# A change to a kernel

A Trainium2 kernel in raw Bass. Each change is traced through the code before it is run; then its result is given, and at the end why.

## The inputs

From the reference program:

~~~python
kernel_name = 'mk_adj_resnorm_d2_adj_r2_625ab3'
~~~

The reference program's inputs, by name, type and shape:

~~~text
x: float32 [8, 1024, 256]
adj: float32 [8, 1024, 1024]
L0_gnn_W1: float32 [512, 256]
L0_gnn_b1: float32 [512]
L0_gnn_gamma: float32 [512]
L0_gnn_beta: float32 [512]
L0_gnn_W2: float32 [256, 512]
L0_gnn_b2: float32 [256]
L1_gnn_W: float32 [256, 512]
~~~

## The kernel

This version passes the check below. Parts that the changes do not touch are left out, as marked.

~~~python
from contextlib import ExitStack
import concourse.bass as bass
from concourse import mybir
F32 = mybir.dt.float32
F32R = mybir.dt.float32r
BF16 = mybir.dt.bfloat16
ALU = mybir.AluOpType
ACT = mybir.ActivationFunctionType
P = 128
NORM_EPS = 1e-5
DEG_EPS = 1e-6
TINY = 1.1754944e-38
PRODUCT_BANKS = {
    "S1": (0, 1, 2, 3, 4, 5, 7, 6),
    "S2": (2, 3, 4, 5),
    "P": (0, 1, 0, 1, 0, 1, 0, 1),
    "M": (2, 3, 2, 3, 2, 3, 2, 3),
    "Q": (4, 5, 4, 5, 4, 5, 4, 5),
    "S3": (0, 1, 2, 3, 4, 5, 0, 1),
    "S4": (2, 3, 4, 5, 0, 1, 2, 3),
    "V": (4, 5, 0, 1, 4, 5, 0, 1),
    "L": (2, 3, 4, 5, 0, 1, 2, 3),
}
SPLIT = 4096.0
ROUND_DOWN = 1.0 - 0.5 / SPLIT
TRANSPOSE_BANKS = (6, 7)
N_BANKS = 8
SECOND_CHUNK = {0: (0, 1, 2, 3), 1: (4, 5), 2: (6, 7)}
LAG_T = 2
LAG_Q = 3
H_SLOTS = 3
DN_LAG = 3
FIRST_DN = 2
def graph_net(nc, x, adj, W1, b1, gamma, beta, W2, b2, WL, out):
    B, C, D = x.shape
    DH = W1.shape[0]
    NT = C // P
    ND = D // P
    NH = DH // P
    CH = 512
    NCH = C // CH
    assert NCH == 2 and NT == 8 and ND == 2 and NH == 4
    Q = 32
    NB = P // Q
    RB = C // NB
    assert RB == Q * NT
    DP = D + 2
    YP = 2 * D + 1
    BETWEEN = {1: ("gamma",), NT - 3: ("W1", "W1"), NT - 2: ("W2", "W2"), NT - 1: ("WL", "WL")}
    N_SIDE = TRANSPOSE_BANKS[0]
    set_of = {}
    def add_set(name, part):
        tb = TRANSPOSE_BANKS[0 if name == "bW2" else len(set_of) % 2]
        set_of[name, part] = tb, sum(other == tb for other, _ in set_of.values())
# ... lines 55 to 61 left out
    add_set("bW2", 0)
    setup_fills = [0] * N_SIDE + [sum(other == tb for other, _ in set_of.values()) for tb in TRANSPOSE_BANKS]
    setup_empties = [1] * N_SIDE + setup_fills[N_SIDE:]
    IN_B = 16 * NB
    OUT_0, OUT_B = 16 * (NT // 2), 16 * NB * (NT // 2)
# ... lines 67 to 69 left out
    def add_job(stage, tile):
        if stage in PRODUCT_BANKS:
            bank = PRODUCT_BANKS[stage][tile]
        else:
            bank = TRANSPOSE_BANKS[turn[0] % 2]
            turn[0] += 1
        bank_of[stage, tile] = bank
        nth[stage, tile] = fills[bank]
        fills[bank] += 1
# ... lines 79 to 102 left out
    with ctx:
        at = [(nc.sbuf_base + 63) // 64 * 64]
        def place(name, shape, dt, offset=None):
            n = 4 if dt != BF16 else 2
            for d in shape[1:]:
                n *= d
            if offset is None:
                offset = at[0]
                at[0] += (n + 63) // 64 * 64
            return nc.alloc_sbuf_tensor_at(name, shape, dt, offset=offset), offset, offset + (n + 63) // 64 * 64
        raw, raw_at, _ = place("raw", [P, NT, C], F32)
        H, _, _ = place("H", [P, NT, C], F32R)
# ... lines 115 to 119 left out
        m_lo, _, _ = place("m_lo", [P, NT, D], F32R)
        x_in, _, _ = place("x_in", [P, NT, D], F32)
        xres, _, _ = place("xres", [P, NT, D], F32)
        w_row, _, _ = place("w_row", [P, C], F32)
        W1_high, _, _ = place("W1_high", [P, ND, DH], F32R)
# ... lines 125 to 127 left out
        WLT, _, _ = place("WLT", [P, ND, 2 * D], F32)
        b1_row, _, _ = place("b1_row", [P, DH], F32)
        b2_row, _, _ = place("b2_row", [P, D], F32)
        bW2_row, _, _ = place("bW2_row", [P, D], F32)
        q_f32, q_at, _ = place("q_f32", [P, 2, D], F32)
# ... lines 133 to 137 left out
        z_cross, _, nxt = place("z_cross", [P, ND, C], F32R, nxt)
        hrow, _, nxt = place("hrow", [P, H_SLOTS, DH], F32, nxt)
        xnT, _, nxt = place("xnT", [P, NH, P], F32, nxt)
        assert nxt <= raw_at + 4 * NT * C
        adjB, _, _ = place("adjB", [P, NT, NB, RB], F32, raw_at)
        yv, _, nxt = place("yv", [P, NT, YP], F32, HT_at)
        o_f32, _, nxt = place("o_f32", [P, 2, D], F32, nxt)
        unread_V, _, _ = place("unread_V", [P, C], F32, nxt)
        unread, _, _ = place("unread", [P, C], BF16, q_at)
        W1n, _, nxt = place("W1n", [P, NH, D], F32, m_hi_at)
        W2n, _, nxt = place("W2n", [P, ND, DH], F32, nxt)
        WLn, _, nxt = place("WLn", [P, ND, 2 * D], F32, nxt)
        beta_row, _, nxt = place("beta_row", [P, DH], F32, nxt)
        bW2_wide, _, nxt = place("bW2_wide", [P, ND, P], F32, nxt)
        gamma_n, _, _ = place("gamma_n", [P, P], F32, nxt)
        def col(n):
            return small[:, n, :]
        (dn, dn_pos, dn_safe, dn_inv, rDn, be_safe, rBe, deg_safe, rdeg, std_h, rstd_h, std_1, rstd_1,
         std_o, rstd_o, gb, rDn_main, rDn_cross, shift_h) = (col(n) for n in (*range(16), 18, 19, 20))
        gamma_c, bW2_c, eps_c = gb[:, 0:NH], gb[:, NH:NH + ND], small[:, 16, 0:1]
        stats, _, _ = place("stats", [P, NT, 6], F32)
        mv, _, _ = place("mv", [P, 3, NT, 2], F32)
        assert NT >= 2 * NH and at[0] <= nc.sbuf_usable_end, (at[0], nc.sbuf_usable_end)
        psum = ctx.enter_context(nc.psum_tensor("bank", [P, N_BANKS, 512], F32))
        banks = [psum[:, n, :] for n in range(N_BANKS)]
        def sem(name):
            return ctx.enter_context(nc.semaphore(name))
        bank_full = [sem(f"bank_full{n}") for n in range(N_BANKS)]
        bank_empty = [sem(f"bank_empty{n}") for n in range(N_BANKS)]
        raw_loaded = [sem(f"raw_loaded{n}") for n in range(NT // 2)]
        adjB_loaded = [sem(f"adjB_loaded{n}") for n in range(NT)]
        first_rows_loaded = [sem(f"first_rows_loaded{n}") for n in range(NT)]
        first_x_loaded = [sem(f"first_x_loaded{n}") for n in range(NT // 2)]
        adjT_ready, first_x_hi = (sem(n) for n in ("adjT_ready", "first_x_hi"))
        x_loaded, w_loaded, W2_loaded, W1_loaded, WL_loaded, gamma_loaded, beta_loaded, bias_loaded, table_loaded = (
            sem(n) for n in ("x_loaded", "w_loaded", "W2_loaded", "W1_loaded", "WL_loaded",
                              "gamma_loaded", "beta_loaded", "bias_loaded",
                              "table_loaded"))
        ident_zero, ident_ready, eps_ready, ones_ready, x_split, x_hi_done, xb_part, xb_ready = (
            sem(n) for n in ("ident_zero", "ident_ready", "eps_ready", "ones_ready", "x_split", "x_hi_done",
                             "xb_part", "xb_ready"))
        q_hi_done, q_split, y_ones = (sem(n) for n in ("q_hi_done", "q_split", "y_ones"))
        H_ready, HT_ready, dn_ready, rDn_part, rDn_ready = (
            sem(n) for n in ("H_ready", "HT_ready", "dn_ready", "rDn_part", "rDn_ready"))
        be_done, rBe_ready, m_hi_done = (sem(n) for n in ("be_done", "rBe_ready", "m_hi_done"))
        relu_done = sem("relu_done")
        z_high_done, z_high_scaled, z_cross_done, shift_done = (
            sem(n) for n in ("z_high_done", "z_high_scaled", "z_cross_done", "shift_done"))
        W1_high_done, W1_cross_done = sem("W1_high_done"), sem("W1_cross_done")
        deg_done, rdeg_done, o_done, sum_done = (sem(n) for n in ("deg_done", "rdeg_done", "o_done", "sum_done"))
        norms = ("h", "1", "o")
        stats_done = sem("stats_done")
        var_done = {n: sem(f"var_done_{n}") for n in norms}
        std_done = {n: sem(f"std_done_{n}") for n in norms}
        rstd_done = {n: sem(f"rstd_done_{n}") for n in norms}
        normed = {n: sem(f"normed_{n}") for n in norms}
        W2T_scaled, bW2_summed, bW2_wide_done = sem("W2T_scaled"), sem("bW2_summed"), sem("bW2_wide_done")
        out_stored = sem("out_stored")
        def bank(stage, tile):
            return banks[bank_of[stage, tile]]
        def full(stage, tile, b):
            n = bank_of[stage, tile]
            return bank_full[n], b * fills[n] + (setup_fills[n] + nth[stage, tile] + 1)
        def emptied(stage, tile, b):
            n = bank_of[stage, tile]
            return bank_empty[n], b * fills[n] + (setup_empties[n] + nth[stage, tile] + 1)
        def free(stage, tile, b):
            n = bank_of[stage, tile]
            return bank_empty[n], b * fills[n] + (setup_empties[n] + nth[stage, tile])
        def set_full(name, part):
            tb, turn = set_of[name, part]
            return bank_full[tb], turn + 1
        def set_empty(name, part):
            tb, turn = set_of[name, part]
            return bank_empty[tb], turn + 1
        def set_bank(name, part):
            return banks[set_of[name, part][0]]
        def fills_bank(ins, stage, tile):
            ins.then_inc(bank_full[bank_of[stage, tile]], 1)
        def empties_bank(ins, stage, tile):
            ins.then_inc(bank_empty[bank_of[stage, tile]], 1)
        def over_graphs(eng, graph):
            with eng.Fori(0, B - 1) as b:
                graph(b, True)
            graph(B - 1, False)
        def store_run(queue, t, a):
            n = a * RB + t * Q
            queue.dma_start(out[B - 1, n:n + Q, :], xres[a * Q:(a + 1) * Q, t, :]).then_inc(out_stored, 16)
        block = ctx.enter_context(nc.Block())
        @block.sync
        def _(sp):
            def load_graph(b):
                for j in range(NT // 2):
                    for a in range(NB):
                        sp.dma_start(raw[a * Q:(a + 1) * Q, 2 * j:2 * j + 2, :],
                                     adj[b, a * RB + 2 * j * Q:a * RB + (2 * j + 2) * Q, :]
                                     .rearrange("(t r) e -> r t e", r=Q)).then_inc(raw_loaded[j], 16)
            def load_first_rows(t):
                sp.dma_start(raw[:, t, :], adj[0, t * P:(t + 1) * P, :]).then_inc(first_rows_loaded[t], 16)
            def load_first_x(j):
                sp.dma_start(x_in[:, 2 * j:2 * j + 2, :],
                             x[0, 2 * j * P:(2 * j + 2) * P, :].rearrange("(t p) d -> p t d", p=P))\
                  .then_inc(first_x_loaded[j], 16)
            def load_adjB(b, t):
                rows = adj[b, :, :].rearrange("(k t r) e -> t r k e", k=NB, t=NT)
                for a in range(NB):
                    sp.dma_start(adjB[a * Q:(a + 1) * Q, t, :, :], rows[t, :, :, a * RB:(a + 1) * RB])\
                      .then_inc(adjB_loaded[t], 16)
            def load_x(b):
                for a in range(NB):
                    sp.dma_start(x_in[a * Q:(a + 1) * Q, :, :],
                                 x[b, a * RB:(a + 1) * RB, :].rearrange("(t r) d -> r t d", r=Q)).then_inc(x_loaded, 16)
            def load_w(b):
                sp.dma_start(w_row[:, :], adj[b, 0, :].partition_broadcast(P)).then_inc(w_loaded, 16)
            load_first_rows(0)
            load_first_rows(1)
            load_first_x(1)
            load_first_rows(2)
            load_first_rows(3)
            load_first_x(2)
            load_first_rows(4)
            load_w(0)
            load_first_rows(5)
            load_first_x(3)
            load_first_rows(6)
            sp.dma_start(W1n[:, :, :], W1.rearrange("(t p) d -> p t d", p=P)).then_inc(W1_loaded, 16)
            load_first_rows(7)
            sp.dma_start(W2n[:, :, :], W2.rearrange("(t p) d -> p t d", p=P)).then_inc(W2_loaded, 16)
            sp.dma_start(beta_row[:, :], beta.partition_broadcast(P)).then_inc(beta_loaded, 16)
            sp.dma_start(WLn[:, :, :], WL.rearrange("(t p) d -> p t d", p=P)).then_inc(WL_loaded, 16)
            sp.dma_start(b1_row[:, :], b1.partition_broadcast(P)).then_inc(bias_loaded, 16)
            sp.dma_start(b2_row[:, :], b2.partition_broadcast(P)).then_inc(bias_loaded, 16)
            def graph(b, more, first):
                if more:
                    sp.wait_ge(dn_ready, b * NT + NT)
                    load_w(b + 1)
                    sp.wait_ge(xb_ready, b * NT + NT)
                    sp.wait_ge(x_split, b * NT + NT)
                    load_x(b + 1)
                    sp.wait_ge(*full("Q", NT - 1, b))
                    load_graph(b + 1)
                    for t in range(NT):
                        sp.wait_ge(H_ready, (b + 1) * NT + t + 1)
                        sp.wait_ge(dn_ready, (b + 1) * NT + t + 1)
                        load_adjB(b + 1, t)
                for j in range(NT // 2 if more else NT // 2 - 1):
                    sp.wait_ge(normed["o"], b * NT + 2 * j + 2)
                    if first:
                        sp.dma_start(out[b, 2 * j * P:(2 * j + 2) * P, :].rearrange("(t p) d -> p t d", p=P),
                                     xres[:, 2 * j:2 * j + 2, :]).then_inc(out_stored, 16)
                    else:
                        for a in range(NB):
                            sp.dma_start(out[b, a * RB + 2 * j * Q:a * RB + (2 * j + 2) * Q, :]
                                         .rearrange("(t r) d -> r t d", r=Q),
                                         xres[a * Q:(a + 1) * Q, 2 * j:2 * j + 2, :]).then_inc(out_stored, 16)
            graph(0, True, True)
            with sp.Fori(1, B - 1) as b:
                graph(b, True, False)
            graph(B - 1, False, False)
            for t in (NT - 2, NT - 1):
                sp.wait_ge(normed["o"], (B - 1) * NT + t + 1)
                for a in range(NB // 2):
                    store_run(sp, t, a)
            sp.wait_ge(out_stored, OUT_0 + OUT_B * (B - 2) + 16 * NB * (NT // 2 + 1))
        @block.gpsimd
        def _(pool):
            nc.gpsimd.memset(ident[:, :], 0.0).then_inc(ident_zero, 1)
            nc.gpsimd.memset(x_hi[:, :, D:DP].bitcast(F32), 1.0).then_inc(ones_ready, 1)
            nc.gpsimd.memset(eps_c, NORM_EPS).then_inc(eps_ready, 1)
            pool.wait_ge(ident_zero, 1)
            nc.gpsimd.affine_select(out=ident[:, :], in_=ident[:, :], compare_op=ALU.not_equal, fill=1.0,
                                    base=0, pattern=[[-1, P]], channel_multiplier=1).then_inc(ident_ready, 1)
            def split_x(b):
                pool.wait_ge(x_hi_done, b)
                for t in range(NT):
                    nc.gpsimd.tensor_tensor(x_lo[:, t, :], x_in[:, t, :], x_hi[:, t, 0:D].bitcast(F32), ALU.subtract)\
                      .then_inc(x_split, 1)
            for j in range(NT // 2):
                pool.wait_ge(first_x_loaded[j], 16)
            pool.wait_ge(bias_loaded, 16 * 2)
            pool.wait_ge(rDn_ready, 2)
            def residual(b):
                for t in range(NT):
                    nc.gpsimd.tensor_tensor(xres[:, t, :], x_in[:, t, :], x_in[:, t, :], ALU.add).then_inc(xb_part, 1)
                for t in range(NT):
                    pool.wait_ge(xb_part, b * NT + t + 1)
                    nc.gpsimd.tensor_tensor(xres[:, t, :], xres[:, t, :], b2_row[:, :], ALU.add).then_inc(xb_ready, 1)
            residual(0)
            def graph(b, more):
                for d in range(ND):
                    pool.wait_ge(*emptied("S2", ND + d, b))
                    nc.gpsimd.tensor_tensor(z_cross[:, d, CH:2 * CH], z_high[:, d, CH:2 * CH].bitcast(F32),
                                            z_low[:, d, CH:2 * CH].bitcast(F32), ALU.subtract).then_inc(z_cross_done, 1)
                for i in range(NT):
                    pool.wait_ge(q_hi_done, b * NT + i + 1)
                    nc.gpsimd.tensor_tensor(x_lo[:, i, :], q_f32[:, i % 2, :], x_hi[:, i, 0:D].bitcast(F32),
                                            ALU.subtract).then_inc(q_split, 1)
                if more:
                    split_x(b + 1)
                    pool.wait_ge(out_stored, b * OUT_B + OUT_0)
                    residual(b + 1)
            over_graphs(pool, graph)
        @block.scalar
        def _(act):
            act.dma_start(x_in[:, 0:2, :], x[0, 0:2 * P, :].rearrange("(t p) d -> p t d", p=P))\
               .then_inc(first_x_loaded[0], 16)
            act.dma_start(gamma_n[0:NH, :], gamma.rearrange("(k p) -> k p", p=P)).then_inc(gamma_loaded, 16)
            act.wait_ge(eps_ready, 1)
            nc.scalar.activation(small[:, 17, 0:1], eps_c, ACT.Sqrt).then_inc(table_loaded, 1)
            def split_x_hi(b):
                act.wait_ge(x_loaded, b * IN_B)
                nc.scalar.activation(x_hi[:, :, 0:D], x_in[:, :, :], ACT.Copy).then_inc(x_hi_done, 1)
            def split_first_x_hi(j):
                act.wait_ge(first_x_loaded[j], 16)
                nc.scalar.activation(x_hi[:, 2 * j:2 * j + 2, 0:D], x_in[:, 2 * j:2 * j + 2, :], ACT.Copy)\
                  .then_inc(first_x_hi, 1)
            def take_weight(name, part, target):
                act.wait_ge(*set_full(name, part))
                nc.scalar.activation(target, set_bank(name, part)[:, :], ACT.Copy)\
                  .then_inc(bank_empty[set_of[name, part][0]], 1)
            def scale_W2(part):
                act.wait_ge(*set_empty("gamma", 0))
                act.wait_ge(*set_full("W2", part))
                k = 2 * part
                nc.scalar.activation(gW2T[:, k, :], set_bank("W2", part)[:, 0:D], ACT.Copy,
                                     scale=gamma_c[:, k:k + 1]).then_inc(W2T_scaled, 1)
                nc.scalar.activation(gW2T[:, k + 1, :], set_bank("W2", part)[:, D:2 * D], ACT.Copy,
                                     scale=gamma_c[:, k + 1:k + 2]).then_inc(bank_empty[set_of["W2", part][0]], 1)
            def take_m_hi(stage, e, b, n):
                act.wait_ge(*full(stage, e, b))
                act.wait_ge(rBe_ready, b * NT + (e + 1 if stage == "S1" else NT))
                nc.scalar.activation(m_hi[:, e, :], bank(stage, e)[:, 0:D], ACT.Identity, scale=rBe[:, e:e + 1])\
                  .then_inc(m_hi_done, 1)
            def root(norm, which, std, i, b):
                act.wait_ge(var_done[norm], b * NT + i + 1)
                nc.scalar.activation(std[:, i:i + 1], mv[:, which, i, 1:2], ACT.Sqrt, bias=eps_c)\
                  .then_inc(std_done[norm], 1)
            def take_adjT(c, half):
                act.wait_ge(*set_full("adj", (c, half)))
                nc.scalar.activation(adjT[:, half * 4:half * 4 + 4, c * P:(c + 1) * P],
                                     set_bank("adj", (c, half))[:, :].rearrange("p (k c) -> p k c", c=P), ACT.Copy)\
                  .then_inc(bank_empty[set_of["adj", (c, half)][0]], 1)
            def take_set(name, part):
                if name == "W1":
                    act.wait_ge(*set_full("W1", part))
                    nc.scalar.activation(W1_high[:, part, :], set_bank("W1", part)[:, :], ACT.Copy, scale=ROUND_DOWN)\
                      .then_inc(W1_high_done, 1)
                elif name == "WL":
                    take_weight("WL", part, WLT[:, part, :])
                elif name == "W2":
                    scale_W2(part)
                else:
                    act.wait_ge(*set_full("gamma", 0))
                    nc.scalar.activation(gamma_c, set_bank("gamma", 0)[:, 0:NH], ACT.Copy)\
                      .then_inc(bank_empty[set_of["gamma", 0][0]], 1)
            split_first_x_hi(0)
            for c in range(NT):
                take_adjT(c, 0)
                if c in BETWEEN:
                    take_set(BETWEEN[c][0], 0)
                if c % 2 == 0 and c + 2 < NT:
                    split_first_x_hi(c // 2 + 1)
                take_adjT(c, 1)
                if len(BETWEEN.get(c, ())) > 1:
                    take_set(BETWEEN[c][1], 1)
            for e in range(NT):
                take_m_hi("S1", e, 0, e)
                if e == 0:
                    act.wait_ge(*set_full("bW2", 0))
                    nc.scalar.activation(bW2_row[:, :], set_bank("bW2", 0)[:, 0:D], ACT.Copy)\
                      .then_inc(bank_empty[set_of["bW2", 0][0]], 1)
            def graph(b, more):
                def take_z_high(ch, d):
                    cols = slice(ch * CH, (ch + 1) * CH)
                    act.wait_ge(*full("S2", ch * ND + d, b))
                    nc.scalar.activation(z_high[:, d, cols], bank("S2", ch * ND + d)[:, :], ACT.Copy,
                                         scale=ROUND_DOWN).then_inc(z_high_done, 1)
                    nc.scalar.activation(z_cross[:, d, cols], bank("S2", ch * ND + d)[:, :], ACT.Copy,
                                         scale=SPLIT * ROUND_DOWN).then_inc(z_high_scaled, 1)
                def centre_h(i):
                    act.wait_ge(shift_done, b * NT + i + 1)
                    nc.scalar.activation(hrow[:, i % H_SLOTS, :], hrow[:, i % H_SLOTS, :], ACT.Identity,
                                         scale=rstd_h[:, i:i + 1], bias=shift_h[:, i:i + 1])\
                      .then_inc(normed["h"], 1)
                def take_x_hi(i):
                    act.wait_ge(*emptied("Q", i, b))
                    nc.scalar.activation(x_hi[:, i, 0:D], q_f32[:, i % 2, :], ACT.Copy).then_inc(q_hi_done, 1)
                act.wait_ge(HT_ready, b * NT + NT)
                act.wait_ge(dn_ready, b * NT + NT)
                take_z_high(0, 0)
                take_z_high(0, 1)
                for s in range(NT + LAG_Q):
                    if s == max(SECOND_CHUNK):
                        take_z_high(1, 0)
                    if 0 <= s - 1 < NT:
                        root("h", 0, std_h, s - 1, b)
                    if s == max(SECOND_CHUNK):
                        take_z_high(1, 1)
                    if s == 1:
                        centre_h(0)
                    if 0 <= s - LAG_T < NT:
                        act.wait_ge(*full("TH", s - LAG_T, b))
                        empties_bank(nc.scalar.activation(xnT[:, :, :].rearrange("p k c -> p (k c)"),
                                                          bank("TH", s - LAG_T)[:, :], ACT.Copy), "TH", s - LAG_T)
                    if s < NT:
                        act.wait_ge(*emptied("P", s, b))
                        nc.scalar.activation(hrow[:, s % H_SLOTS, :], hrow[:, s % H_SLOTS, :], ACT.Relu)\
                          .then_inc(relu_done, 1)
# ... lines 446 to 454 left out
                def take_x1T(i):
                    act.wait_ge(*full("TX", i, b))
                    empties_bank(nc.scalar.activation(x1T[:, i % 2, :, :].rearrange("p k c -> p (k c)"),
                                                      bank("TX", i)[:, 0:D], ACT.Copy), "TX", i)
                for i in range(NT - 2):
                    root("1", 1, std_1, i, b)
# ... lines 461 to 464 left out
                for i in range(NT):
                    act.wait_ge(*full("V", i, b))
                    empties_bank(nc.scalar.activation(yv[:, i, 0:2 * D], bank("V", i)[:, :], ACT.Copy), "V", i)
                    if i + 2 < NT:
                        take_x1T(i + 2)
                for i in range(NT):
                    if not more and i == NT - 1:
                        act.wait_ge(normed["o"], (B - 1) * NT + NT - 1)
                        for a in range(NB // 2, NB):
                            store_run(act, NT - 2, a)
                    root("o", 2, std_o, i, b)
                if not more:
                    act.wait_ge(normed["o"], (B - 1) * NT + NT)
                    for a in range(NB // 2, NB):
                        store_run(act, NT - 1, a)
                if more:
                    for e in range(NT):
                        take_m_hi("S1", e, b + 1, e)
            over_graphs(act, graph)
        @block.vector
        def _(dve):
            def build_first_H(c):
                dve.wait_ge(first_rows_loaded[c], 16)
                nc.vector.tensor_scalar(H[:, c, :], raw[:, c, :], 0.0, None, ALU.not_equal).then_inc(H_ready, 1)
            def build_H_tile(c, b):
                dve.wait_ge(raw_loaded[c // 2], b * IN_B)
                nc.vector.tensor_scalar(H[:, c, :].rearrange("p (t k r) -> p t k r", t=NT, k=NB),
                                        raw[:, c, :].rearrange("p (k t r) -> p t k r", k=NB, t=NT), 0.0, None,
                                        ALU.not_equal).then_inc(H_ready, 1)
            def sum_Dn(c, b, into, loaded):
                dve.wait_ge(*loaded)
                if c == 0:
                    dve.wait_ge(w_loaded, b * 16 + 16)
                else:
                    dve.wait_ge(dn_ready, b * NT + c)
                nc.vector.scalar_tensor_tensor(out=into[:, :], in0=raw[:, c, :], scalar=0.0, in1=w_row[:, :],
                                               op0=ALU.not_equal, op1=ALU.mult,
                                               accum_out=dn[:, c:c + 1]).then_inc(dn_ready, 1)
            def build_rDn(b):
                dve.wait_ge(dn_ready, b * NT + NT)
                nc.vector.tensor_scalar(dn_pos, dn, 0.0, None, ALU.is_gt).then_inc(rDn_part, 1)
                nc.vector.tensor_scalar(dn_safe, dn, TINY, None, ALU.max).then_inc(rDn_part, 1)
                dve.wait_ge(rDn_part, b * 4 + 2)
                nc.vector.reciprocal(dn_inv, dn_safe).then_inc(rDn_part, 1)
                dve.wait_ge(rDn_part, b * 4 + 3)
                nc.vector.tensor_tensor(rDn, dn_inv, dn_pos, ALU.mult).then_inc(rDn_part, 1)
                dve.wait_ge(rDn_part, b * 4 + 4)
                nc.vector.tensor_scalar(rDn_main, rDn, 1.0 + 1.0 / SPLIT, None, ALU.mult).then_inc(rDn_ready, 1)
                nc.vector.tensor_scalar(rDn_cross, rDn, -1.0 / SPLIT, None, ALU.mult).then_inc(rDn_ready, 1)
            def inverse_root(norm, std, rstd, i, b):
                dve.wait_ge(std_done[norm], b * NT + i + 1)
                nc.vector.reciprocal(rstd[:, i:i + 1], std[:, i:i + 1]).then_inc(rstd_done[norm], 1)
            def centre(norm, which, rows, rstd, i, b):
                dve.wait_ge(rstd_done[norm], b * NT + i + 1)
                nc.vector.tensor_scalar(rows, rows, mv[:, which, i, 0:1], rstd[:, i:i + 1],
                                        ALU.subtract, ALU.mult).then_inc(normed[norm], 1)
            def moments(norm, which, src, i, b):
                nc.vector.bn_stats(stats[:, i, :], src)
                dve.drain()
                nc.vector.bn_aggr(mv[:, which, i, :], stats[:, i, :]).then_inc(var_done[norm], 1)
            def take_m_lo(stage, e, b, n):
                dve.wait_ge(m_hi_done, b * (2 * NT) + (n + 1))
                empties_bank(nc.vector.scalar_tensor_tensor(
                    out=m_lo[:, e, :], in0=bank(stage, e)[:, 0:D], scalar=rBe[:, e:e + 1],
                    in1=m_hi[:, e, :].bitcast(F32), op0=ALU.mult, op1=ALU.subtract), stage, e)
            def build_HT_columns(c):
                for half in range(2):
                    dve.wait_ge(*set_empty("adj", (c, half)))
                nc.vector.tensor_scalar(HT[:, :, c * P:(c + 1) * P], adjT[:, :, c * P:(c + 1) * P], 0.0, None,
                                        ALU.not_equal).then_inc(HT_ready, 1)
            def transpose_blocks(t, b):
                dve.wait_ge(adjB_loaded[t], (b - 1) * (16 * NB) + 16 * NB)
                nc.vector.transpose(adjT[:, :, t * P:(t + 1) * P],
                                    adjB[:, t, :, :].rearrange("p k (j c) -> p j k c", c=Q)).then_inc(adjT_ready, 1)
            def build_HT_rows(k, b):
                dve.wait_ge(adjT_ready, (b - 1) * NT + NT)
                nc.vector.tensor_scalar(HT[:, k, :], adjT[:, k, :], 0.0, None, ALU.not_equal).then_inc(HT_ready, 1)
            for n in range(N_SIDE):
                nc.vector.memset(banks[n][:, 0:1], 0.0).then_inc(bank_empty[n], 1)
            def sum_bW2():
                dve.wait_ge(W2_loaded, 16)
                dve.wait_ge(beta_loaded, 16)
                dve.wait_ge(dn_ready, FIRST_DN)
                for o in range(ND):
                    if o > 0:
                        dve.wait_ge(bW2_summed, o)
                    nc.vector.scalar_tensor_tensor(out=unread[:, 0:DH], in0=W2n[:, o, :], scalar=1.0,
                                                   in1=beta_row[:, :], op0=ALU.mult, op1=ALU.mult,
                                                   accum_out=bW2_c[:, o:o + 1]).then_inc(bW2_summed, 1)
                for o in range(ND):
                    dve.wait_ge(bW2_summed, o + 1)
                    nc.vector.tensor_copy(bW2_wide[:, o, :], bW2_c[:, o:o + 1].to_broadcast([P, P]))\
                      .then_inc(bW2_wide_done, 1)
            def take_rBe(e, b):
                dve.wait_ge(*full("S1", e, b))
                nc.vector.tensor_scalar(be_safe[:, e:e + 1], bank("S1", e)[:, D:D + 1], 1.0, None, ALU.max)\
                  .then_inc(be_done, 1)
                dve.wait_ge(be_done, b * NT + e + 1)
                nc.vector.reciprocal(rBe[:, e:e + 1], be_safe[:, e:e + 1]).then_inc(rBe_ready, 1)
            def take_first_rBe():
                for e in range(N_SIDE):
                    dve.wait_ge(*full("S1", e, 0))
                nc.vector.tensor_scalar(be_safe[:, 0:N_SIDE], psum[:, 0:N_SIDE, D:D + 1].rearrange("p e c -> p (e c)"),
                                        1.0, None, ALU.max).then_inc(be_done, N_SIDE)
                dve.wait_ge(be_done, N_SIDE)
                nc.vector.reciprocal(rBe[:, 0:N_SIDE], be_safe[:, 0:N_SIDE]).then_inc(rBe_ready, N_SIDE)
            def take_W1_low(d):
                dve.wait_ge(W1_high_done, d + 1)
                nc.vector.tensor_tensor(W1_low[:, d, :], set_bank("W1", d)[:, :], W1_high[:, d, :].bitcast(F32),
                                        ALU.subtract).then_inc(bank_empty[set_of["W1", d][0]], 1)
            def take_W1_cross(d):
                dve.wait_ge(*set_empty("W1", d))
                nc.vector.scalar_tensor_tensor(out=W1_cross[:, d, :], in0=W1_low[:, d, :].bitcast(F32), scalar=-SPLIT,
                                               in1=W1_high[:, d, :].bitcast(F32), op0=ALU.mult, op1=ALU.add)\
                  .then_inc(W1_cross_done, 1)
            def split_first_x_lo(tiles):
                for t in tiles:
                    nc.vector.tensor_tensor(x_lo[:, t, :], x_in[:, t, :], x_hi[:, t, 0:D].bitcast(F32), ALU.subtract)\
                      .then_inc(x_split, 1)
            for c in range(NT):
                build_first_H(c)
                if c % 2 == 0:
                    dve.wait_ge(first_x_hi, c // 2 + 1)
                    split_first_x_lo((c, c + 1))
                if c >= 2:
                    build_HT_columns(c - 2)
                if c == NT - 3:
                    sum_Dn(0, 0, unread, (first_rows_loaded[0], 16))
                if c == NT - 2:
                    take_W1_low(0)
                    take_W1_low(1)
            for t in range(1, FIRST_DN):
                sum_Dn(t, 0, unread, (first_rows_loaded[t], 16))
            sum_bW2()
            take_first_rBe()
            take_m_lo("S1", 0, 0, 0)
            build_HT_columns(NT - 2)
            take_m_lo("S1", 1, 0, 1)
            build_HT_columns(NT - 1)
            for e in range(2, N_SIDE):
                take_m_lo("S1", e, 0, e)
            for e in range(N_SIDE, NT):
                take_rBe(e, 0)
                take_m_lo("S1", e, 0, e)
            for t in range(FIRST_DN, NT):
                sum_Dn(t, 0, unread, (first_rows_loaded[t], 16))
            take_W1_cross(0)
            take_W1_cross(1)
            build_rDn(0)
            def graph(b, more):
                dve.wait_ge(bias_loaded, 16 * 2)
                dve.wait_ge(rDn_ready, b * 2 + 2)
                def take_z_low(ch, d):
                    cols = slice(ch * CH, (ch + 1) * CH)
                    dve.wait_ge(z_high_scaled, b * (NCH * ND) + ch * ND + d + 1)
                    empties_bank(nc.vector.scalar_tensor_tensor(
                        out=z_low[:, d, cols], in0=bank("S2", ch * ND + d)[:, :], scalar=SPLIT,
                        in1=z_cross[:, d, cols].bitcast(F32), op0=ALU.mult, op1=ALU.subtract), "S2", ch * ND + d)
                def take_q(i):
                    dve.wait_ge(*full("Q", i, b))
                    if i >= 2:
                        dve.wait_ge(q_split, b * NT + i - 1)
                    empties_bank(nc.vector.tensor_tensor(q_f32[:, i % 2, :], bank("Q", i)[:, 0:D],
                                                         bW2_row[:, :], ALU.add), "Q", i)
                take_z_low(0, 0)
                take_z_low(0, 1)
                for d in range(ND):
                    dve.wait_ge(*emptied("S2", d, b))
                    nc.vector.tensor_tensor(z_cross[:, d, 0:CH], z_high[:, d, 0:CH].bitcast(F32),
                                            z_low[:, d, 0:CH].bitcast(F32), ALU.subtract).then_inc(z_cross_done, 1)
                def moments_h(i):
                    dve.wait_ge(relu_done, b * NT + i + 1)
                    moments("h", 0, hrow[:, i % H_SLOTS, :], i, b)
                def shift_of(i):
                    inverse_root("h", std_h, rstd_h, i, b)
                    dve.wait_ge(rstd_done["h"], b * NT + i + 1)
                    nc.vector.tensor_scalar(shift_h[:, i:i + 1], mv[:, 0, i, 0:1], rstd_h[:, i:i + 1], -1.0,
                                            ALU.mult, ALU.mult).then_inc(shift_done, 1)
                for s in range(NT + LAG_Q):
                    if s in (1, 2):
                        moments_h(s - 1)
                    if s < NT:
                        dve.wait_ge(*full("M", s, b))
                        empties_bank(nc.vector.scalar_tensor_tensor(
                            out=hrow[:, s % H_SLOTS, :], in0=bank("M", s)[:, :], scalar=rDn_cross[:, s:s + 1],
                            in1=b1_row[:, :], op0=ALU.mult, op1=ALU.add), "M", s)
                    if 2 < s <= NT:
                        moments_h(s - 1)
# ... lines 653 to 656 left out
                    if s < NT:
                        dve.wait_ge(*full("P", s, b))
                        dve.wait_ge(*emptied("M", s, b))
                        empties_bank(nc.vector.scalar_tensor_tensor(
                            out=hrow[:, s % H_SLOTS, :], in0=bank("P", s)[:, :], scalar=rDn_main[:, s:s + 1],
                            in1=hrow[:, s % H_SLOTS, :], op0=ALU.mult, op1=ALU.add), "P", s)
                    if 1 < s <= NT:
                        shift_of(s - 1)
# ... lines 665 to 671 left out
                for e in range(NT):
                    take_m_lo("S3", e, b, NT + e)
                    if more and e >= DN_LAG:
                        sum_Dn(e - DN_LAG, b + 1, unread, (raw_loaded[(e - DN_LAG) // 2], (b + 1) * IN_B))
                dve.wait_ge(xb_ready, b * NT + NT)
                for i in range(NT + 1):
                    if i < NT:
                        dve.wait_ge(*full("S4", i, b))
                        empties_bank(nc.vector.scalar_tensor_tensor(
                            out=xres[:, i, :], in0=bank("S4", i)[:, 0:D], scalar=rDn[:, i:i + 1],
                            in1=xres[:, i, :], op0=ALU.mult, op1=ALU.add), "S4", i)
                    if i > 0:
                        inverse_root("1", std_1, rstd_1, i - 1, b)
                    if i < NT:
                        dve.wait_ge(*emptied("S4", i, b))
                        nc.vector.bn_stats(stats[:, i, :], xres[:, i, :]).then_inc(stats_done, 1)
                    if i > 0:
                        if i < NT:
                            dve.wait_ge(stats_done, b * NT + i + 1)
                        centre("1", 1, xres[:, i - 1, :], rstd_1, i - 1, b)
                    if i < NT:
                        if i == 0:
# ... lines 694 to 696 left out
                if more:
                    for c in range(NT):
                        build_H_tile(c, b + 1)
                        if c >= NT - DN_LAG:
                            sum_Dn(c, b + 1, unread_V, (raw_loaded[c // 2], (b + 1) * IN_B))
                    build_rDn(b + 1)
                for i in range(NT + 1):
# ... lines 704 to 712 left out
                    if i > 0:
                        centre("o", 2, xres[:, i - 1, :], rstd_o, i - 1, b)
                    if i < NT:
                        dve.wait_ge(rdeg_done, b * NT + i + 1)
                        empties_bank(nc.vector.scalar_tensor_tensor(
                            out=o_f32[:, i % 2, :], in0=bank("L", i)[:, 0:D], scalar=rdeg[:, i:i + 1],
                            in1=yv[:, i, 0:D], op0=ALU.mult, op1=ALU.add), "L", i)
                        dve.wait_ge(*emptied("L", i, b))
                        nc.vector.scalar_tensor_tensor(out=xres[:, i, :], in0=o_f32[:, i % 2, :], scalar=0.0,
                                                       in1=xres[:, i, :], op0=ALU.max, op1=ALU.add)\
                          .then_inc(sum_done, 1)
                        dve.wait_ge(sum_done, b * NT + i + 1)
                        moments("o", 2, xres[:, i, :], i, b)
                        if more:
                            transpose_blocks(i, b + 1)
# ... lines 728 to 737 left out
        def _(pe):
            mm = nc.tensor.matmul
            pe.wait_ge(ident_ready, 1)
            def transpose_four(name, part, four):
                tb, turn = set_of[name, part]
                if turn > 0:
                    pe.wait_ge(bank_empty[tb], turn)
                for j, src in enumerate(four):
                    last = nc.tensor.transpose(banks[tb][:, j * P:(j + 1) * P], src, ident[:, :])
                last.then_inc(bank_full[tb], 1)
            def tiled(stage, b, n_cols, ready, parts, operands, group=2, behind_k=None, before_last=None):
                def one(i, k):
                    for part in range(parts):
                        lhsT, rhs = operands(k, i, part)
                        last = mm(bank(stage, i)[:, 0:n_cols], lhsT, rhs, start=(k == 0 and part == 0),
                                  stop=(k == NT - 1 and part == parts - 1))
                    if k == NT - 1:
                        fills_bank(last, stage, i)
# ... lines 756 to 769 left out
            def H_columns(c, e):
                return H[:, c, e * P:(e + 1) * P]
            def s1_step(e, c, b):
                lhsT = H_columns(c, e)
                hi = (bank("S1", e)[:, 0:DP], lhsT, x_hi[:, c, :])
                lo = (bank("S1", e)[:, 0:D], lhsT, x_lo[:, c, :])
                for n, args in enumerate((hi, lo) if c < NT - 1 else (lo, hi)):
                    last = mm(*args, start=(c == 0 and n == 0), stop=(c == NT - 1 and n == 1))
                if c == NT - 1:
                    fills_bank(last, "S1", e)
            def transpose_adj(c, half):
                transpose_four("adj", (c, half), [raw[:, c, k * P:(k + 1) * P] for k in range(4 * half, 4 * half + 4)])
            def transpose_set(name, part):
                if name == "W1":
                    pe.wait_ge(W1_loaded, 16)
                    transpose_four("W1", part, [W1n[:, h, part * P:(part + 1) * P] for h in range(NH)])
                elif name == "WL":
                    pe.wait_ge(WL_loaded, 16)
                    transpose_four("WL", part, [WLn[:, o, (side * ND + part) * P:(side * ND + part + 1) * P]
                                                for side in range(2) for o in range(ND)])
                elif name == "W2":
                    pe.wait_ge(W2_loaded, 16)
                    transpose_four("W2", part, [W2n[:, o, k * P:(k + 1) * P]
                                                for k in (2 * part, 2 * part + 1) for o in range(ND)])
                elif name == "gamma":
                    pe.wait_ge(gamma_loaded, 16)
                    tb, turn = set_of["gamma", 0]
                    pe.wait_ge(bank_empty[tb], turn)
# ... lines 798 to 803 left out
            for c in range(NT):
                pe.wait_ge(first_rows_loaded[c], 16)
                transpose_adj(c, 0)
                if c == 0:
                    transpose_adj(c, 1)
                pe.wait_ge(H_ready, c + 1)
                pe.wait_ge(x_split, c + 1)
                for e in range(N_SIDE):
                    if c == 0:
                        pe.wait_ge(*free("S1", e, 0))
# ... lines 814 to 819 left out
                    s1_step(e, c, 0)
            for e in range(N_SIDE, NT):
                pe.wait_ge(*free("S1", e, 0))
                for c in range(NT):
                    if e == N_SIDE and c == NT - 3:
                        transpose_set("bW2", 0)
                    s1_step(e, c, 0)
            pe.wait_ge(W2T_scaled, NH // 2)
            def graph(b, more):
                def s2_step(ch, k):
                    for d in range(ND):
                        job = ch * ND + d
                        if k == 0:
                            pe.wait_ge(*free("S2", job, b))
                        for n, m in enumerate((m_hi, m_lo)):
                            last = mm(bank("S2", job)[:, :], m[:, k, d * P:(d + 1) * P],
                                      HT[:, k, ch * CH:(ch + 1) * CH], start=(k == 0 and n == 0),
                                      stop=(k == NT - 1 and n == 1))
                        if k == NT - 1:
                            fills_bank(last, "S2", job)
# ... lines 840 to 844 left out
                def take_product_Q(i):
                    pe.wait_ge(*free("Q", i, b))
                    pe.wait_ge(*emptied("TH", i, b))
                    for k in range(NH):
                        last = mm(bank("Q", i)[:, 0:D], xnT[:, k, :], gW2T[:, k, :],
                                  start=(k == 0), stop=(k == NH - 1))
                    fills_bank(last, "Q", i)
                def transpose_hidden(i):
                    pe.wait_ge(*free("TH", i, b))
                    pe.wait_ge(normed["h"], b * NT + i + 1)
                    for k in range(NH):
                        last = nc.tensor.transpose(bank("TH", i)[:, k * P:(k + 1) * P],
                                                   hrow[:, i % H_SLOTS, k * P:(k + 1) * P], ident[:, :])
                    fills_bank(last, "TH", i)
                def last_of_Q(c):
                    i = NT - LAG_Q + c
                    if i < NT:
                        take_product_Q(i)
                    if i + 1 < NT:
                        transpose_hidden(i + 1)
# ... lines 865 to 888 left out
                def transpose_x1(i):
                    pe.wait_ge(*free("TX", i, b))
                    pe.wait_ge(normed["1"], b * NT + i + 1)
                    for d in range(ND):
                        last = nc.tensor.transpose(bank("TX", i)[:, d * P:(d + 1) * P],
                                                   xres[:, i, d * P:(d + 1) * P], ident[:, :])
                    fills_bank(last, "TX", i)
                tiled("S3", b, D, lambda c: pe.wait_ge(q_split, b * NT + c + 1), 2,
# ... lines 897 to 922 left out
_INS = ['x', 'adj', 'L0_gnn_W1', 'L0_gnn_b1', 'L0_gnn_gamma', 'L0_gnn_beta', 'L0_gnn_W2', 'L0_gnn_b2', 'L1_gnn_W']
def kernel(**inputs):
# ... lines 925 to 930 left out
    for name in _INS:
        a = _np.ascontiguousarray(inputs[name])
        arrays[f"in_{name}_dram"] = a
        args.append(nc.dram_tensor(f"in_{name}_dram", a.shape, _mybir.dt.from_np(a.dtype), kind="ExternalInput").ap())
    shape = inputs['x'].shape
    args.append(nc.dram_tensor("out_0_dram", shape, _mybir.dt.from_np(_np.dtype('float32')),
# ... lines 937 to 941 left out
~~~

## The check

Each version is built for the chip and then run in the instruction-level simulator with its race detector on. The run must end, and the outputs must be finite and agree with the reference within bounds. A version can fail by a data race, a semaphore race, a deadlock, NaN or inf, wrong values, a read of memory that it has not written, or a refusal by the build. The simulator fills memory that was never written with NaN and refuses most reads of bytes that still belong to an earlier tile.

## Change 1, to the kernel above

~~~diff
--- before.py
+++ after.py
@@ -169,9 +169,9 @@
         first_rows_loaded = [sem(f"first_rows_loaded{n}") for n in range(NT)]
         first_x_loaded = [sem(f"first_x_loaded{n}") for n in range(NT // 2)]
         adjT_ready, first_x_hi = (sem(n) for n in ("adjT_ready", "first_x_hi"))
-        x_loaded, w_loaded, W2_loaded, W1_loaded, WL_loaded, gamma_loaded, beta_loaded, bias_loaded, table_loaded = (
+        x_loaded, w_loaded, W2_loaded, W1_loaded, WL_loaded, gamma_loaded, beta_loaded, bias_loaded, b2_loaded, table_loaded = (
             sem(n) for n in ("x_loaded", "w_loaded", "W2_loaded", "W1_loaded", "WL_loaded",
-                              "gamma_loaded", "beta_loaded", "bias_loaded",
+                              "gamma_loaded", "beta_loaded", "bias_loaded", "b2_loaded",
                               "table_loaded"))
         ident_zero, ident_ready, eps_ready, ones_ready, x_split, x_hi_done, xb_part, xb_ready = (
             sem(n) for n in ("ident_zero", "ident_ready", "eps_ready", "ones_ready", "x_split", "x_hi_done",
@@ -266,7 +266,6 @@
             sp.dma_start(beta_row[:, :], beta.partition_broadcast(P)).then_inc(beta_loaded, 16)
             sp.dma_start(WLn[:, :, :], WL.rearrange("(t p) d -> p t d", p=P)).then_inc(WL_loaded, 16)
             sp.dma_start(b1_row[:, :], b1.partition_broadcast(P)).then_inc(bias_loaded, 16)
-            sp.dma_start(b2_row[:, :], b2.partition_broadcast(P)).then_inc(bias_loaded, 16)
             def graph(b, more, first):
                 if more:
                     sp.wait_ge(dn_ready, b * NT + NT)
@@ -312,17 +311,17 @@
                 for t in range(NT):
                     nc.gpsimd.tensor_tensor(x_lo[:, t, :], x_in[:, t, :], x_hi[:, t, 0:D].bitcast(F32), ALU.subtract)\
                       .then_inc(x_split, 1)
-            for j in range(NT // 2):
-                pool.wait_ge(first_x_loaded[j], 16)
-            pool.wait_ge(bias_loaded, 16 * 2)
-            pool.wait_ge(rDn_ready, 2)
+            for t in range(NT):
+                pool.wait_ge(xb_part, t + 1)
+                if t == 0:
+                    pool.wait_ge(b2_loaded, 16)
+                nc.gpsimd.tensor_tensor(xres[:, t, :], xres[:, t, :], b2_row[:, :], ALU.add).then_inc(xb_ready, 1)
             def residual(b):
                 for t in range(NT):
                     nc.gpsimd.tensor_tensor(xres[:, t, :], x_in[:, t, :], x_in[:, t, :], ALU.add).then_inc(xb_part, 1)
                 for t in range(NT):
                     pool.wait_ge(xb_part, b * NT + t + 1)
                     nc.gpsimd.tensor_tensor(xres[:, t, :], xres[:, t, :], b2_row[:, :], ALU.add).then_inc(xb_ready, 1)
-            residual(0)
             def graph(b, more):
                 for d in range(ND):
                     pool.wait_ge(*emptied("S2", ND + d, b))
@@ -341,6 +340,7 @@
         def _(act):
             act.dma_start(x_in[:, 0:2, :], x[0, 0:2 * P, :].rearrange("(t p) d -> p t d", p=P))\
                .then_inc(first_x_loaded[0], 16)
+            act.dma_start(b2_row[:, :], b2.partition_broadcast(P)).then_inc(b2_loaded, 16)
             act.dma_start(gamma_n[0:NH, :], gamma.rearrange("(k p) -> k p", p=P)).then_inc(gamma_loaded, 16)
             act.wait_ge(eps_ready, 1)
             nc.scalar.activation(small[:, 17, 0:1], eps_c, ACT.Sqrt).then_inc(table_loaded, 1)
@@ -351,6 +351,9 @@
                 act.wait_ge(first_x_loaded[j], 16)
                 nc.scalar.activation(x_hi[:, 2 * j:2 * j + 2, 0:D], x_in[:, 2 * j:2 * j + 2, :], ACT.Copy)\
                   .then_inc(first_x_hi, 1)
+            def double_first_x(j):
+                nc.scalar.activation(xres[:, 2 * j:2 * j + 2, :], x_in[:, 2 * j:2 * j + 2, :], ACT.Copy, scale=2.0)\
+                  .then_inc(xb_part, 2)
             def take_weight(name, part, target):
                 act.wait_ge(*set_full(name, part))
                 nc.scalar.activation(target, set_bank(name, part)[:, :], ACT.Copy)\
@@ -398,6 +401,8 @@
                 if c % 2 == 0 and c + 2 < NT:
                     split_first_x_hi(c // 2 + 1)
                 take_adjT(c, 1)
+                if c % 2 == 0:
+                    double_first_x(c // 2)
                 if len(BETWEEN.get(c, ())) > 1:
                     take_set(BETWEEN[c][1], 1)
             for e in range(NT):
@@ -591,11 +596,13 @@
                 if c == NT - 3:
                     sum_Dn(0, 0, unread, (first_rows_loaded[0], 16))
                 if c == NT - 2:
+                    sum_Dn(1, 0, unread, (first_rows_loaded[1], 16))
                     take_W1_low(0)
-                    take_W1_low(1)
-            for t in range(1, FIRST_DN):
-                sum_Dn(t, 0, unread, (first_rows_loaded[t], 16))
+            take_W1_low(1)
             sum_bW2()
+            take_W1_cross(0)
+            take_W1_cross(1)
+            sum_Dn(2, 0, unread, (first_rows_loaded[2], 16))
             take_first_rBe()
             take_m_lo("S1", 0, 0, 0)
             build_HT_columns(NT - 2)
@@ -605,14 +612,13 @@
                 take_m_lo("S1", e, 0, e)
             for e in range(N_SIDE, NT):
                 take_rBe(e, 0)
+                sum_Dn(3 + e - N_SIDE, 0, unread, (first_rows_loaded[3 + e - N_SIDE], 16))
                 take_m_lo("S1", e, 0, e)
-            for t in range(FIRST_DN, NT):
+            for t in range(3 + NT - N_SIDE, NT):
                 sum_Dn(t, 0, unread, (first_rows_loaded[t], 16))
-            take_W1_cross(0)
-            take_W1_cross(1)
             build_rDn(0)
             def graph(b, more):
-                dve.wait_ge(bias_loaded, 16 * 2)
+                dve.wait_ge(bias_loaded, 16)
                 dve.wait_ge(rDn_ready, b * 2 + 2)
                 def take_z_low(ch, d):
                     cols = slice(ch * CH, (ch + 1) * CH)
~~~

### Trace

1. The hunks in order.
 - A semaphore `b2_loaded` is added.
 - The SP load of `b2_row` on `bias_loaded` goes.
 - Pool loses its waits on `first_x_loaded`, `bias_loaded` and `rDn_ready` and the call `residual(0)`; it gets a loop that adds `b2_row` to `xres` behind `xb_part`.
 - ACT starts the `b2_row` load.
 - ACT gets `double_first_x(j)`, which writes `xres` from `x_in` and adds 2 to `xb_part`, called at even c.
 - On DVE, `sum_Dn(1)` moves to c = 6, `take_W1_low(1)` after the loop, `take_W1_cross` and `sum_Dn(2)` before `take_first_rBe`, `sum_Dn(3)` and `sum_Dn(4)` between `take_rBe` and `take_m_lo`.
 - The DVE graph waits for `bias_loaded` 16.

2. Names: the left side of the tuple now has ten names and the generator ten strings, `"b2_loaded"` before `"table_loaded"` on both sides. The unpacking holds. About a hundred semaphores are created, against the 256 on the core, of which some are reserved.

3. `b2_row`: the writer is `act.dma_start(b2_row[:, :], b2.partition_broadcast(P)).then_inc(b2_loaded, 16)`. The only printed reader is Pool. It waits for 16 at t = 0, before its first read, and later `residual(b)` calls follow on the same queue behind that wait. One DMA owns the semaphore, so 16 means that all of it landed.

4. `bias_loaded` now totals 16, from `b1_row` alone. Is a wait for 32 left that nothing can meet? The Pool wait is removed and the DVE one reads `dve.wait_ge(bias_loaded, 16)`. `graph` is partly left out, so an unseen wait cannot be excluded, but no printed line holds one. DVE reads `b1_row` only after that wait.

5. `double_first_x(j)` carries no wait. Has `x_in[:, 2j:2j+2]` landed? For j = 0, `split_first_x_hi(0)` waits for `first_x_loaded[0]` before the loop. For j = 1 the call `split_first_x_hi(c // 2 + 1)` comes at c = 0 and the doubling at c = 2. For j = 3 the split comes at c = 4 and the doubling at c = 6. ACT passed each wait earlier in its own queue, so the bytes are there. The operands are F32 SBUF to SBUF with an immediate scale, a legal ACTIVATE, and 2.0·x equals x + x exactly.

6. `xres` has its own place, with no offset, and no earlier writer. Staging of the weights starts at `m_hi_at`: 4096 + 4096 + 4096 + 2048 + 1024 + 512 = 15872 bytes, inside the 16384 of `m_hi` and `m_lo`, the latter printed directly before `x_in`. So an early write of `xres` hits no weight, given that `m_hi` (its line is left out) directly precedes `m_lo`.

7. `xb_part` counts: ACT gives 2, 4, 6, 8. Pool waits for 1, 2, 3, ..., 8. Tile 0 waits for 1, met by the first add, which covers tiles 0 and 1; tile 2 waits for 3, met by the second; tile 7 by the fourth. Could an increment out of order meet one? The PSUM page of the Trainium skill gives the ScalarE queue as strict FIFO, and all increments here come from that one queue. Next, `residual(1)` adds from Pool, but Pool has by then waited for 8, so ACT's adds are all in; its waits are 9 to 16. The second incrementer is ordered.

8. The `x_in` overwrite: SP does `load_x(1)` after `dn_ready` 8, `xb_ready` 8 and `x_split` 8. Formerly `xb_ready` covered Pool's own read of `x_in`. Now Pool's add at t = 7 waits for `xb_part` 8, hence for ACT's four reads; `xb_ready` 8 follows. The removed `first_x_loaded` waits on Pool guarded only that read. Pool's later read of `x_in` in `split_x(1)` is behind `x_hi_done`, behind `x_loaded`.

9. Did `rDn_ready` on Pool order anything else? Pool next waits for `emptied("S2", ...)`, an increment of DVE's `take_z_low`, itself after `build_rDn(0)` and `rDn_ready` 2. In the prologue Pool now touches only `xres` and `b2_row`, which DVE first touches after `xb_ready` 8. Nothing lost.

10. DVE sums: order 0 (c = 5), 1 (c = 6), 2, then e = 6 gives 3, e = 7 gives 4, then `range(5, 8)` gives 5, 6, 7. Each once, ascending, each waiting for `dn_ready` ≥ its index, so the shared `unread` writes are ordered. `sum_bW2` also writes `unread`: it waits for `dn_ready` 2, met by sums 0 and 1. Its second loop waits for `bW2_summed` 2, so `sum_Dn(2)` cannot overlap it. Row loads are awaited per tile, and `w_loaded` by sum 0.

11. Does the later `take_W1_low(1)` close a cycle? PE must not refill the W1 part 1 bank until DVE empties it. DVE first does c = 7: `build_first_H(7)` needs a load only; `build_HT_columns(5)` needs both halves of adj 5 taken by ACT. The sets for c = 5 are adj half 0, W1 part 0, adj half 1, W1 part 1 as ACT takes them; `transpose_set`'s call sites on PE are left out, but a PE order matching ACT's lets adj half 1 come before W1 part 1. W1 part 1 may wait for W1 part 0's emptying, done at c = 6 after `build_HT_columns(4)`, which needs earlier sets only. PE's stall at a W2 set then ends when DVE passes c = 7. `x_split` 8 was reached at c = 6 and `H_ready` 8 at c = 7, so no loop appears.

12. `take_W1_cross(d)` waits for `set_empty("W1", d)`, given by DVE's own `take_W1_low(d)` earlier in its queue, and `W1_high` is complete because W1_low waited for it. Does an early W1_cross write overlie staged bytes? Its `place` line is left out between `W1_high` and `WLT`, in the run of printed places without offsets; no line shows an alias.

13. The staged `W2n` sits under `m_hi`, which ACT writes only after `rBe_ready`. That still follows `sum_bW2` on DVE, whose reads are awaited through `bW2_summed`. Sums 3 and 4 read `raw`, `w_row` and no PSUM, so no bank conflict with ACT's read of S1. `raw` is overlaid by `z_high` and `z_cross`, whose ACT writes wait for `dn_ready` 8.

14. Weighing: waits and counts agree everywhere printed. The riskiest new access is ACT's read of `x_in` in `double_first_x` against SP's `load_x(1)`; `pool.wait_ge(xb_part, t + 1)` followed by `xb_ready` closes it. The remaining doubt is in hidden lines. The forecast is a pass.

Verdict before the run: it passes the check (chance of passing: 88 in 100).

### Result

The version passed the check.

## Why change 1 passed

A near version failed with a semaphore race:

~~~text
SemaphoreRace: Pool (I-614) waits for semaphore $149 bias_loaded >= 16, which can be met by Activation (I-759) (incremented it to 16) and also by SP (I-109) (incremented it to 32): on hardware the wait may pass after either.
~~~

From that version to this one:

~~~diff
--- before.py
+++ after.py
@@ -170,7 +170,7 @@
         first_x_loaded = [sem(f"first_x_loaded{n}") for n in range(NT // 2)]
         adjT_ready, first_x_hi = (sem(n) for n in ("adjT_ready", "first_x_hi"))
-        x_loaded, w_loaded, W2_loaded, W1_loaded, WL_loaded, gamma_loaded, beta_loaded, bias_loaded, table_loaded = (
+        x_loaded, w_loaded, W2_loaded, W1_loaded, WL_loaded, gamma_loaded, beta_loaded, bias_loaded, b2_loaded, table_loaded = (
             sem(n) for n in ("x_loaded", "w_loaded", "W2_loaded", "W1_loaded", "WL_loaded",
-                              "gamma_loaded", "beta_loaded", "bias_loaded",
+                              "gamma_loaded", "beta_loaded", "bias_loaded", "b2_loaded",
                               "table_loaded"))
         ident_zero, ident_ready, eps_ready, ones_ready, x_split, x_hi_done, xb_part, xb_ready = (
@@ -315,5 +315,5 @@
                 pool.wait_ge(xb_part, t + 1)
                 if t == 0:
-                    pool.wait_ge(bias_loaded, 16)
+                    pool.wait_ge(b2_loaded, 16)
                 nc.gpsimd.tensor_tensor(xres[:, t, :], xres[:, t, :], b2_row[:, :], ALU.add).then_inc(xb_ready, 1)
             def residual(b):
@@ -341,5 +341,5 @@
             act.dma_start(x_in[:, 0:2, :], x[0, 0:2 * P, :].rearrange("(t p) d -> p t d", p=P))\
                .then_inc(first_x_loaded[0], 16)
-            act.dma_start(b2_row[:, :], b2.partition_broadcast(P)).then_inc(bias_loaded, 16)
+            act.dma_start(b2_row[:, :], b2.partition_broadcast(P)).then_inc(b2_loaded, 16)
             act.dma_start(gamma_n[0:NH, :], gamma.rearrange("(k p) -> k p", p=P)).then_inc(gamma_loaded, 16)
             act.wait_ge(eps_ready, 1)
@@ -619,5 +619,5 @@
             build_rDn(0)
             def graph(b, more):
-                dve.wait_ge(bias_loaded, 16 * 2)
+                dve.wait_ge(bias_loaded, 16)
                 dve.wait_ge(rDn_ready, b * 2 + 2)
                 def take_z_low(ch, d):
~~~

The change brings `b2_row` in by a DMA from the Activation queue while `b1_row` still comes from SP. The place that could most easily have broken is Pool's single wait before it reads `b2_row`. This version gives that load a semaphore of its own: `.then_inc(b2_loaded, 16)` on `act.dma_start(b2_row...)`, and `pool.wait_ge(b2_loaded, 16)` at t = 0. One DMA increments it, so 16 has one meaning.

In the near version both loads added 16 to `bias_loaded`, and Pool waited for 16. The message names exactly this: the wait can be met by Activation's increment "to 16" or by SP's "to 32". If SP's load landed first, Pool could add a `b2_row` that had not arrived. The parent kernel was safe with a shared semaphore because every printed wait asked for `16 * 2`, the full total.

With the loads separated, `bias_loaded` totals 16, and DVE's `dve.wait_ge(bias_loaded, 16)` covers `b1_row`, the operand that DVE reads.

The deciding rule is the message's: a wait that different increments can meet is a race when the increment it did not count is ordered neither after the wait nor after the increments it counted, as with these two loads from different queues. The Trainium skill's DMA page supports it, since it orders no DMAs across engines and asks for a dedicated semaphore.

On a chip. No chip run of this version is shown, and a pass in the simulator leaves that open.

The trace in hindsight. Step 3 decided it: "One DMA owns the semaphore, so 16 means that all of it landed". Step 4 recounted `bias_loaded` at 16 and found both readers adjusted; steps 5 to 8 closed the other new risk, the doubling on Activation, with `xb_part` at 2, 4, 6, 8 against waits 1 to 8. Step 9's "touches only `xres` and `b2_row`" holds for the new loop alone: Pool's prologue also writes `ident`, the last columns of `x_hi` and `eps_c`, as it did before the change, ahead of the removed waits. Step 14 ranked the `x_in` overwrite as the riskiest access, while the near version broke at the `b2_row` wait. Step 6 (place of `m_hi`), step 11 (PE order of the sets) and step 12 (place of `W1_cross`) rested on left-out lines; the pass settles them for the simulator, as it does step 4's doubt about an unseen wait for 32.

To carry over. When one of two loads counted on one semaphore moves to another queue and a wait asks for less than the full total, check that each such wait can be met by one load only, the other's increment being ordered after the wait or after the increments it counts; a semaphore per load removes the question.
